# A change to a kernel

A Trainium2 kernel in raw Bass. Each change is traced through the code before it is run; then its result is given, and at the end why.

## The inputs

From the reference program:

~~~python
kernel_name = 'mk_macaron_d2_jaxref_r8_5c5668'
~~~

The reference program's inputs, by name, type and shape:

~~~text
L0_attn_x: float32 [4, 512, 128]
L0_attn_W_q: float32 [1024, 128]
L0_attn_W_k: float32 [1024, 128]
L0_attn_W_v: float32 [1024, 128]
L0_attn_W_o: float32 [128, 1024]
L0_ffn_Wg: float32 [128, 8]
L0_ffn_bg: float32 [8]
L0_ffn_W1: float32 [8, 128, 512]
L0_ffn_b1: float32 [8, 512]
L0_ffn_W2: float32 [8, 512, 128]
L0_ffn_b2: float32 [8, 128]
L1_attn_W_Q: float32 [128, 128]
L1_attn_W_K: float32 [128, 128]
L1_attn_W_V: float32 [128, 128]
L1_attn_W_K_prime: float32 [128, 128]
L1_attn_W_O: float32 [128, 128]
L1_attn_alpha: float32 []
L1_ffn_Wqkv: float32 [6, 128, 3072]
L1_ffn_q_scale: float32 [6, 64]
L1_ffn_k_scale: float32 [6, 64]
L1_ffn_Wo: float32 [6, 1024, 128]
L1_ffn_ln_g: float32 [6, 128]
L1_ffn_ln_b: float32 [6, 128]
L1_ffn_W1: float32 [6, 128, 682]
L1_ffn_b1: float32 [6, 682]
L1_ffn_W2: float32 [6, 341, 128]
L1_ffn_b2: float32 [6, 128]
~~~

## The kernel

This version passes the check below. Parts that the changes do not touch are left out, as marked.

~~~python
from contextlib import ExitStack
import numpy as np
import concourse.bass as bass
from concourse import mybir
ALU = mybir.AluOpType
ACT = mybir.ActivationFunctionType
AX_X = mybir.AxisListType.X
F32 = mybir.dt.float32
BF16 = mybir.dt.bfloat16
P = 128
D = 128
SEQS, T = 4, 512
TILES = T // P
NTOK = SEQS * T
LN_EPS = 1e-5
EXPERTS, HID = 8, 512
HBLK = HID // P
LIN_HEADS, LIN_DK = 16, 64
DEPTH, HEADS, DH, WINDOW = 6, 16, 64, 32
INNER = HEADS * DH
# ... lines 21 to 23 left out
FF = int(D * 4 * 2 / 3)
FBLK = -(-FF // P)
# ... lines 26 to 58 left out
    def sem(name):
        used.append(nc.alloc_semaphore(f"{stage}_{name}"))
        return used[-1]
    return sem
def layernorm_block(nc, M, src, dst, name, shifted=None, full=None):
    WIDE = 32
    with ExitStack() as ctx:
        sem = stage_semaphores(nc, ctx, name)
        sb = lambda n, s: ctx.enter_context(nc.sbuf_tensor(f"{name}_{n}", s, F32))
        mean_full, centred, squared, var_full, step, rstd_full, out_ready, opened = (
            sem(n) for n in ("mean_full", "centred", "squared", "var_full", "step", "rstd_full", "out_ready", "opened"))
        sq = sb("sq", [P, SEQS, T])
        var, rstd, tmp = (sb(n, [P, SEQS * TILES]) for n in ("var", "rstd", "tmp"))
# ... lines 72 to 96 left out
        if full is not None:
# ... lines 98 to 104 left out
            def _(pool):
                pool.wait_ge(M.full_loaded, 16 * M.full_dmas)
                pool.tensor_scalar(M.f_other[:, :], M.sel[:, SUM_ROW:SUM_ROW + 1], -1.0, 1.0, ALU.mult, ALU.add).then_inc(M.f_folded, 1)
                pool.tensor_scalar(M.f_coefs[:, 1:2], M.alpha[:, :], -1.0, 1.0, ALU.mult, ALU.add).then_inc(M.f_folded, 1)
# ... lines 109 to 113 left out
                pool.tensor_tensor(M.f_coefs[:, :], M.f_coefs[:, :], M.f_other[:, :].broadcast_to([P, 2]), ALU.mult).then_inc(M.f_folded, 1)
                pool.wait_ge(M.f_folded, 4)
                pool.tensor_tensor(M.f_coefs[:, :], M.f_coefs[:, :], M.sel[:, SUM_ROW:SUM_ROW + 1].broadcast_to([P, 2]),
                                   ALU.add).then_inc(M.f_prepared, 1)
# ... lines 118 to 125 left out
        def _(act):
            for s in range(SEQS):
                act.wait_ge(centred, s + 1)
                act.activation(sq[:, s, :], dst[:, seq(s)], ACT.Square).then_inc(squared, 1)
        @block.vector
        def _(dve):
            for s in range(SEQS):
                dve.wait_ge(mean_full, s + 1)
                dve.tensor_tensor(dst[:, seq(s)], src[:, seq(s)], MEAN[s], ALU.subtract).then_inc(centred, 1)
            dve.wait_ge(var_full, 1)
# ... lines 136 to 147 left out
def expert_block(nc, M, W, name, layers):
# ... lines 149 to 153 left out
    with ExitStack() as ctx:
        sem = stage_semaphores(nc, ctx, name)
        sb = lambda n, s, d=F32: ctx.enter_context(nc.sbuf_tensor(f"{name}_{n}", s, d))
# ... lines 157 to 168 left out
        halves = sb("halves", [P, 2, 2, INNER])
# ... lines 170 to 178 left out
        spread = sb("spread", [P, 2, NTOK])
# ... lines 180 to 256 left out
        def _(act):
# ... lines 258 to 269 left out
            for s in range(SEQS):
                act.wait_ge(logits_full, s + 1)
                act.activation(prob[:, seq(s)], ACC[s][0:EXPERTS, :], ACT.Sigmoid, bias=M.bg[:, :]).then_inc(prob_ready, 1)
            for i in range(UNITS):
# ... lines 274 to 277 left out
                act.activation(hid[:, i % HELD, :], HB[i % 4], ACT.Relu,
                               bias=M.b1[:, e * HBLK + k:e * HBLK + k + 1]).then_inc(relu_done, 1)
# ... lines 280 to 282 left out
        def _(pool):
            def rest_of_tokens(s):
                pool.wait_ge(x_cut, s + 1)
                pool.tensor_tensor(x_lo[:, seq(s)], M.xh[:, seq(s)], x_bits[:, seq(s)], ALU.subtract).then_inc(x_split, 1)
            def rest_of_weights(e):
# ... lines 288 to 290 left out
                pool.tensor_tensor(w_lo[:, e % 2, :], w1[:, e % 2, :], w_bits[:, :], ALU.subtract).then_inc(w_split, 1)
# ... lines 292 to 294 left out
            def rest_of_chunk(c):
                pool.wait_ge(chunk_cut, c + 1)
                pool.tensor_tensor(halves[:, c % 2, 1, :], raw[:, c % 2, :], halves[:, c % 2, 0, :],
                                   ALU.subtract).then_inc(chunk_split, 1)
            def store_chunk(c):
                L, k = CHUNKS[c]
                pool.wait_ge(chunk_split, c + 1)
                pool.dma_start(M.parted[L, :, k, :, :], halves[:, c % 2, :, :]).then_inc(chunk_stored[c % 2], 16)
# ... lines 303 to 319 left out
        def _(dve):
# ... lines 321 to 359 left out
            for s in range(SEQS):
                dve.wait_ge(second_done, UNITS - (SEQS - 1 - s) * HBLK)
                dve.scalar_tensor_tensor(out=M.x[:, seq(s)], in0=ACC[s], scalar=0.5, in1=M.x[:, seq(s)],
                                         op0=ALU.mult, op1=ALU.add).then_inc(x_updated, 1)
def linear_attention_block(nc, M):
    with ExitStack() as ctx:
        sem = stage_semaphores(nc, ctx, "lin")
        sb = lambda n, s, d=F32: ctx.enter_context(nc.sbuf_tensor(f"lin_{n}", s, d))
# ... lines 368 to 382 left out
        def _(pe):
# ... lines 384 to 398 left out
            for s in range(SEQS):
                pe.wait_ge(copied_qk, s + 1)
                for i in range(TILES):
                    mm = pe.transpose(B[s][:, i * P:(i + 1) * P], M.xh[:, (s * TILES + i) * P:(s * TILES + i + 1) * P],
                                      M.ident[:, :])
# ... lines 404 to 440 left out
        def _(dve):
# ... lines 442 to 452 left out
            for s in range(SEQS):
                dve.wait_ge(out_full, s + 1)
                dve.tensor_tensor(M.x[:, s * T:(s + 1) * T], M.x[:, s * T:(s + 1) * T], B[s][:, :],
                                  ALU.add).then_inc(x_updated, 1)
def local_transformer_block(nc, M, W, name):
# ... lines 458 to 460 left out
    with ExitStack() as ctx:
        sem = stage_semaphores(nc, ctx, name)
        sb = lambda n, s, d=F32: ctx.enter_context(nc.sbuf_tensor(f"{name}_{n}", s, d))
# ... lines 464 to 466 left out
        qT_ready, kT_ready, outT_ready, q_squared, k_squared, exp_done, v_ready, pt_ready = (
            sem(n) for n in ("qT_ready", "kT_ready", "outT_ready", "q_squared", "k_squared", "exp_done", "v_ready",
                             "pt_ready"))
        q_rotated, z_attn, max_ready, e_ready, k_rotated, p_summed, recip_ready, p_ready = (
            sem(n) for n in ("q_rotated", "z_attn", "max_ready", "e_ready", "k_rotated", "p_summed", "recip_ready", "p_ready"))
        q_added, q_ready, k_added, k_ready = (
            sem(n) for n in ("q_added", "q_ready", "k_added", "k_ready"))
# ... lines 474 to 485 stand in the diff
        gate_bias_loaded, lin_bias_loaded, norm_loaded = (
            sem(n) for n in ("gate_bias_loaded", "lin_bias_loaded", "norm_loaded"))
# ... lines 488 to 490 left out
        pe_passed, pool_passed, sp_passed = (sem(n) for n in ("pe_passed", "pool_passed", "sp_passed"))
        zs = M.zs
# ... lines 493 to 497 left out
        w2 = sb("w2", [P, FBLK * D])
        vec = sb("vec", [P, 2 * FBLK + 3])
# ... lines 500 to 509 left out
        V2 = sb("V2", [P, KEPT, TILES, T])
        negmax, total, recip = (sb(n, [P, HEADS]) for n in ("negmax", "total", "recip"))
# ... lines 512 to 519 stand in the diff
        def weights(L, k):
            return w_hl[:, (3 * L + PLACE[k]) % SLOTS, :, :]
        pair = lambda b: M.psum[:, b:b + 2, :].rearrange("p a n -> p (a n)")
        WB, XB, YB, FB, ZB = 0, 2, 4, 6, 7
# ... lines 524 to 527 left out
        spread_heads = lambda a, n: a.rearrange("p (c q o) -> p c q o", c=2, o=1).broadcast_to([P, 2, PAIRS, n])
        def upto(L, t, m=1):
            return L * (TS * m) + (t + 1 + CREDIT) * m
        def upto_seq(L, s, m=1):
            return L * (SEQS * m) + (s + 1 + CREDIT) * m
# ... lines 533 to 535 left out
        def lasts(t):
            return t % TILES == TILES - 1
        @block.sync
        def _(sp):
            def load_scales(L):
                sp.dma_start(scales[:, :, :],
                             W["scales"][ds(L, 1), :].broadcast_to([P, 4 * DH]).rearrange("p (a d) -> p a d", d=DH)
# ... lines 543 to 550 left out
            def load_vec(L, a, b, loaded):
                sp.dma_start(vec[:, a:b], W["vec"][ds(L, 1), :, a:b].rearrange("o p n -> p (o n)")).then_inc(loaded, 16)
            def load_values(L, t):
                i, b = t % TILES, (L * TS + t) % KEPT
                sp.wait_ge(v_ready, upto(L, t))
# ... lines 556 to 562 left out
            def refill(L, n):
                if n == 2:
                    sp.wait_ge(y_full, upto(L, -1))
                    sp.sem_inc(sp_passed, 1)
                    load_wo(L)
                if n == 5:
                    sp.wait_ge(xn_ready, upto_seq(L, -1))
                    sp.sem_inc(sp_passed, 1)
                    load_vec(L, 2 * FBLK + 1, 2 * FBLK + 3, norm_loaded)
                if n == 7:
                    sp.wait_ge(gelu_done, upto_seq(L, -1, FBLK))
                    sp.sem_inc(sp_passed, 1)
                    load_vec(L, FBLK + 1, 2 * FBLK + 1, gate_bias_loaded)
                if n == 8:
                    sp.wait_ge(lin_full, upto_seq(L, -1, FBLK))
                    sp.sem_inc(sp_passed, 1)
                    load_w1(L)
                    sp.wait_ge(ffn_full, upto_seq(L, -1))
                    sp.sem_inc(sp_passed, 1)
                    load_w2(L)
                    sp.wait_ge(z_ffn, upto_seq(L, -1))
                    sp.sem_inc(sp_passed, 1)
                    load_vec(L, 0, FBLK + 1, lin_bias_loaded)
            def step(L, n, live, later):
# ... lines 587 to 589 left out
                if n == 1 and live(n):
                    sp.wait_ge(tables_ready, L * 4 + 4)
                    sp.sem_inc(sp_passed, 1)
# ... lines 593 to 595 left out
            load_vec(0, 2 * FBLK + 1, 2 * FBLK + 3, norm_loaded)
            load_vec(0, FBLK + 1, 2 * FBLK + 1, gate_bias_loaded)
            load_w1(0)
            load_w2(0)
            load_vec(0, 0, FBLK + 1, lin_bias_loaded)
# ... lines 601 to 611 left out
        def _(pe):
# ... lines 613 to 626 left out
            def project_k(L, t, full):
# ... lines 628 to 632 left out
                if full:
                    pe.wait_ge(pt_ready, upto(L, t - 3))
                else:
                    pe.wait_ge(k_rotated, upto(L, t - 1))
                    pe.wait_ge(kT_ready, upto(L, t - 2))
                project(XB, L, t, 1, k_full)
            def project_v(L, t, full):
# ... lines 640 to 643 left out
                else:
                    pe.wait_ge(v_ready, upto(L, t - 1))
                project(YB, L, t, 2, v_full)
            def project_q(L, t, full):
                if t == 0:
                    pe.wait_ge(wq_loaded, L * 32 + 32)
                if full:
                    pe.wait_ge(outT_ready, upto(L, t - 3))
# ... lines 652 to 654 left out
            def turn_k(L, t, follows):
# ... lines 656 to 658 left out
                else:
                    pe.wait_ge(pt_ready, upto(L, t - 2))
                turn(XB, qk_k, tk_full)
            def turn_q(L, t, follows):
                pe.wait_ge(q_ready, upto(L, t))
                if follows:
                    pe.wait_ge(v_ready, upto(L, t + 1))
# ... lines 666 to 668 left out
            def scores(L, t):
                i = t % TILES
                pe.wait_ge(qT_ready, upto(L, t))
                for c in range(2):
                    pe.matmul(M.bank[YB + c], M.ident16[:, :],
                              M.mask[:, int(i > 0), :].rearrange("p (o k) -> p o k", o=1).broadcast_to([P, PAIRS, 2 * WINDOW]),
                              start=True, stop=False, skip_group_check=True)
                pe.wait_ge(kT_ready, upto(L, t))
                pe.sem_inc(pe_passed, 1)
# ... lines 678 to 684 left out
            def turn_probs(L, t, follows):
                pe.wait_ge(p_ready, upto(L, t))
                if follows:
                    pe.wait_ge(kT_ready, upto(L, t + 1))
                else:
                    pe.wait_ge(pt_ready, upto(L, t - 1))
                turn(XB, prob, pt_full)
            def values(L, t, follows):
# ... lines 693 to 695 left out
                else:
                    pe.wait_ge(outT_ready, upto(L, t - 1))
                pe.wait_ge(v2_loaded[i], v2_count(L, t))
                pe.wait_ge(pt_ready, upto(L, t))
                pe.sem_inc(pe_passed, 1)
# ... lines 701 to 709 left out
            def output(L, t):
                i, s = t % TILES, t // TILES
                if t == 0:
# ... lines 713 to 749 stand in the diff
                    if t == TILES - 1:
                        pe.wait_ge(w1_loaded, L * 16 + 16)
                    pe.wait_ge(xn_ready, upto_seq(L, s))
                else:
                    pe.wait_ge(gelu_done, upto_seq(L, s, FBLK) - (FBLK - k))
                pe.matmul(M.bank[FB][0:blk(k), :], w1[:, FF + k * P:FF + k * P + blk(k)], xn[:, :],
                          start=True, stop=True).then_inc(gate_full, 1)
            def lin(L, t, k, newest):
                s = t // TILES
                if k == 0:
                    pe.wait_ge(z_attn, upto(L, newest))
                elif k == 1:
                    pe.wait_ge(hid_ready, upto_seq(L, s, FBLK) - 2)
                    pe.wait_ge(z_attn, upto(L, newest))
                else:
                    pe.wait_ge(gelu_done, upto_seq(L, s, FBLK))
                bank = FB if k == 2 else ZB
                pe.matmul(M.bank[bank][0:blk(k), :], w1[:, k * P:k * P + blk(k)], xn[:, :],
                          start=True, stop=True).then_inc(lin_full, 1)
# ... lines 769 to 776 stand in the diff
                                   start=(k == 0), stop=(k == FBLK - 1))
                mm.then_inc(ffn_full, 1)
            def step(L, n, live):
                newest = n - 4 if live(n - 4) else -1
                if live(n):
                    project_k(L, n, live(n - 3))
                if live(n - 4):
# ... lines 784 to 798 stand in the diff
                    turn_k(L, n - 1, live(n))
                    turn_q(L, n - 1, live(n))
                if live(n - 7) and lasts(n - 7):
                    lin(L, n - 7, 0, newest)
                if live(n - 6) and lasts(n - 6):
                    gate(L, n - 6, 0)
# ... lines 805 to 815 stand in the diff
                    scores(L, n - 1)
            pe.wait_ge(cleared, 3)
            for n in range(TS):
                step(0, n, lambda t: t >= 0)
            for L in range(1, DEPTH):
                for n in range(TS):
                    step(L, n, lambda t: True)
            for n in range(9):
# ... lines 824 to 830 stand in the diff
                act.wait_ge(z_cut, L * SEQS + s + 1)
                if L * SEQS + s >= 2:
                    act.wait_ge(q_full, upto(L, (s - 1) * TILES - 1))
                act.activation(z_hi[:, s % 2, :], z_bits[:, :], ACT.Copy).then_inc(z_high, 1)
            def square_q(L, t):
                act.wait_ge(q_full, upto(L, t))
                act.wait_ge(k_totalled, upto(L, t))
                act.activation(sq[:, :], W_, ACT.Square).then_inc(q_squared, 1)
            def square_k(L, t):
                act.wait_ge(k_full, upto(L, t))
                act.wait_ge(q_totalled, upto(L, t - 1))
                act.activation(sq[:, :], X_, ACT.Square).then_inc(k_squared, 1)
            def copy_v(L, t):
# ... lines 844 to 847 left out
                act.activation(V[:, (L * TS + t) % KEPT, :, :].rearrange("p c n -> p (c n)"), Y_, ACT.Copy).then_inc(v_ready, 1)
            def copy_q(L, t):
                act.wait_ge(tq_full, upto(L, t))
                act.activation(qT[:, :, :].rearrange("p q n -> p (q n)"), Y_, ACT.Copy).then_inc(qT_ready, 1)
            def copy_k(L, t):
                i = t % TILES
                act.wait_ge(tk_full, upto(L, t))
                act.activation(kT[:, :, WINDOW + i * P:WINDOW + (i + 1) * P], X_.rearrange("p (q n) -> p q n", n=P),
                               ACT.Copy).then_inc(kT_ready, 1)
            def copy_out(L, t):
                act.wait_ge(pv_full, upto(L, t))
                act.activation(outT[:, :, :, :].rearrange("p c m n -> p (c m n)"), W_, ACT.Copy).then_inc(outT_ready, 1)
            def exponential(L, t):
                act.wait_ge(e_ready, upto(L, t))
                flat = prob[:, :, :, :].rearrange("p q c k -> p (q c k)")
                act.activation(flat, flat, ACT.Exp).then_inc(exp_done, 1)
# ... lines 864 to 877 stand in the diff
                    act.wait_ge(gate_bias_loaded, L * 16 + 16)
                act.wait_ge(gate_full, upto_seq(L, t // TILES, FBLK) - (FBLK - 1 - k))
                act.activation(gg[0:blk(k), k, :], M.bank[FB][0:blk(k), :], ACT.Gelu,
                               bias=vec[0:blk(k), FBLK + 1 + k:FBLK + 2 + k]).then_inc(gelu_done, 1)
# ... lines 882 to 889 stand in the diff
                    square_k(L, n)
                if live(n - 2):
                    exponential(L, n - 2)
                if live(n - 3):
                    copy_out(L, n - 3)
                if live(n - 7) and lasts(n - 7):
# ... lines 896 to 901 stand in the diff
                if live(n - 6) and lasts(n - 6):
                    affine(L, n - 6)
                if live(n - 1):
# ... lines 905 to 916 left out
            for n in range(9):
                step(DEPTH, n, lambda t: t < 0)
# ... lines 919 to 925 stand in the diff
            def load_part(L, k, h, loaded):
                pool.dma_start(weights(L, k)[:, h, :], M.parted[L, :, k, h, :]).then_inc(loaded, 16)
# ... lines 928 to 937 left out
            def root(L, t):
                step = L * (TS * 9) + t * 9
                pool.wait_ge(guess_ready, upto(L, t))
# ... lines 941 to 944 left out
                pool.sem_inc(pool_passed, 1)
                pool.tensor_scalar(ru[:, :], rt[:, :], 0.375, -1.25, ALU.mult, ALU.add).then_inc(root_step, 1)
# ... lines 947 to 949 left out
                pool.sem_inc(pool_passed, 1)
                pool.tensor_scalar(ru[:, :], ru[:, :], 1.875, None, ALU.add).then_inc(root_step, 1)
# ... lines 952 to 958 left out
                pool.sem_inc(pool_passed, 1)
                pool.tensor_scalar(rt[:, :], rt[:, :], -0.5, 1.5, ALU.mult, ALU.add).then_inc(root_step, 1)
                pool.wait_ge(root_step, step + 9)
                pool.tensor_tensor(rn[:, :], rn[:, :], rt[:, :], ALU.mult).then_inc(root_ready, 1)
            def total_of(L, t, rotated, rc, rs, added):
                pool.wait_ge(rotated, upto(L, t))
                pool.tensor_tensor(rc, rc, rs[:, :], ALU.add).then_inc(added, 1)
# ... lines 966 to 971 left out
            def rest_of_tokens(L, s):
# ... lines 973 to 975 left out
                pool.tensor_tensor(z_lo[:, s % 2, :], zs[:, s, 0:T], z_bits[:, :], ALU.subtract).then_inc(z_split, 1)
# ... lines 977 to 980 left out
            def factors(L, first):
                if first == 2:
                    pool.wait_ge(scales_loaded, L * 16 + 16)
                for a in range(first, first + 2):
                    pool.tensor_tensor(rot[:, a, :, :], M.tables[:, a, :, :],
                                       scales[:, a, :].rearrange("p (o d) -> p o d", o=1).broadcast_to([P, TILES, DH]),
# ... lines 987 to 1004 stand in the diff
                if n in (3, 5) and L + 1 < DEPTH:
                    pool.wait_ge(k_full, upto(L, -1))
# ... lines 1007 to 1029 left out
                if live(n - 5) and lasts(n - 5):
# ... lines 1031 to 1036 left out
                    step(L, n, lambda t: True)
            for n in range(5):
                step(DEPTH, n, lambda t: t < 0)
# ... lines 1040 to 1046 stand in the diff
                dve.wait_ge(scales_loaded, 16)
                for a in (2, 3, 0, 1):
                    dve.tensor_tensor(rot[:, a, :, :], M.tables[:, a, :, :],
                                      scales[:, a, :].rearrange("p (o d) -> p o d", o=1).broadcast_to([P, TILES, DH]),
                                      ALU.mult).then_inc(tables_ready, 1)
            def cut_tokens(L, s):
                dve.wait_ge(z_ffn, upto_seq(L, s - SEQS))
# ... lines 1054 to 1056 left out
                dve.tensor_scalar(z_bits[:, :].bitcast(I32), zs[:, s, 0:T].bitcast(I32), LOW_BITS, None,
                                  ALU.bitwise_and).then_inc(z_cut, 1)
            def by_cosine(L, t, c, squared, bank, rc, ready, before):
                dve.wait_ge(squared, upto(L, t))
                dve.wait_ge(ready, upto(L, t - before))
                dve.tensor_tensor(heads(rc), heads(bank),
                                  rot[:, c, t % TILES, :].rearrange("p (o d) -> p o d", o=1).broadcast_to([P, HEADS, DH]),
                                  ALU.mult)
            def total_squares(L, t, a, totalled):
                dve.tensor_reduce(ssq[:, a:a + HEADS], heads(sq[:, :]), AX_X, ALU.add).then_inc(totalled, 1)
            def floored(L, t):
                dve.wait_ge(k_totalled, upto(L, t))
                dve.wait_ge(q_totalled, upto(L, t))
                dve.tensor_scalar(ssq[:, :], ssq[:, :], 1e-24, None, ALU.max).then_inc(floor_ready, 1)
            def guess(L, t):
                dve.wait_ge(floor_ready, upto(L, t))
                dve.tensor_scalar(rn[:, :].bitcast(I32), ssq[:, :].bitcast(I32), -0.5, float(0x5F3759DF), ALU.mult,
                                  ALU.add).then_inc(guess_ready, 1)
            def by_sine(L, t, c, bank, rs, rotated):
                dve.tensor_tensor(
                    rs[:, :].rearrange("p (h a d) -> p h a d", a=2, d=DH // 2),
                    bank.rearrange("p (h a d) -> p h a d", a=2, d=DH // 2)[:, :, ::-1, :],
                    rot[:, c, t % TILES, :].rearrange("p (o a d) -> p o a d", o=1, a=2).broadcast_to([P, HEADS, 2, DH // 2]),
# ... lines 1080 to 1084 left out
            def subtract(L, t):
                dve.wait_ge(max_ready, upto(L, t))
                dve.tensor_tensor(pair_major(prob[:, :, :, :]), by_pair(Y_), spread_heads(negmax[:, :], 2 * WINDOW),
                                  ALU.add).then_inc(e_ready, 1)
            def sum_probs(L, t):
                dve.wait_ge(exp_done, upto(L, t))
                dve.tensor_reduce(total[:, :].rearrange("p (c q) -> p c q", c=2), pair_major(prob[:, :, :, :]), AX_X,
                                  ALU.add).then_inc(p_summed, 1)
# ... lines 1093 to 1095 left out
            def add_attention(L, t):
                s, i = t // TILES % SEQS, t % TILES
                dve.wait_ge(y_full, upto(L, t))
                dve.tensor_tensor(zs[0:64, s, i * P:(i + 1) * P], zs[0:64, s, i * P:(i + 1) * P],
# ... lines 1100 to 1115 stand in the diff
                dve.wait_ge(lin_full, upto_seq(L, t // TILES, FBLK) - (FBLK - 1 - k))
                bank = FB if k == 2 else ZB
                dve.scalar_tensor_tensor(out=gg[0:blk(k), k, :], in0=M.bank[bank][0:blk(k), :], scalar=vec[0:blk(k), k:k + 1],
                                         in1=gg[0:blk(k), k, :], op0=ALU.add, op1=ALU.mult).then_inc(hid_ready, 1)
            def add_ffn(L, t):
                s = t // TILES
                r = s % SEQS
                dve.wait_ge(ffn_full, upto_seq(L, s))
                dve.scalar_tensor_tensor(out=zs[0:64, r, 0:T], in0=M.bank[ZB][0:64, :],
                                         scalar=vec[0:64, FBLK:FBLK + 1], in1=zs[0:64, r, 0:T],
                                         op0=ALU.add, op1=ALU.add)
                dve.scalar_tensor_tensor(out=zs[64:P, r, 1:T + 1], in0=M.bank[ZB][64:P, :],
                                         scalar=vec[64:P, FBLK:FBLK + 1], in1=zs[64:P, r, 1:T + 1],
                                         op0=ALU.add, op1=ALU.add).then_inc(z_ffn, 1)
                if L * SEQS + s >= (DEPTH - 1) * SEQS:
                    x_out = M.x[:, r * T:(r + 1) * T]
                    dve.wait_ge(z_ffn, upto_seq(L, s))
                    dve.scalar_tensor_tensor(out=x_out[0:64], in0=zs[0:64, r, 0:T], scalar=0.5, in1=x_out[0:64],
                                             op0=ALU.mult, op1=ALU.add)
                    dve.scalar_tensor_tensor(out=x_out[64:P], in0=zs[64:P, r, 1:T + 1], scalar=0.5, in1=x_out[64:P],
                                             op0=ALU.mult, op1=ALU.add).then_inc(x_added, 1)
            def step(L, n, live):
                if live(n):
# ... lines 1139 to 1142 left out
                    by_cosine(L, n, 2, k_squared, X_, rc_k[:, n % 2, :], k_ready, 2)
# ... lines 1144 to 1147 left out
                        dve.wait_ge(k_added, L * TS + n)
                    by_sine(L, n, 3, X_, rs_k, k_rotated)
                if live(n - 9) and lasts(n - 9):
# ... lines 1151 to 1163 stand in the diff
                    if n == 0:
                        dve.wait_ge(tables_ready, L * 4 + 4)
                    by_cosine(L, n, 0, q_squared, W_, rc_q[:, :], q_ready, 1)
# ... lines 1167 to 1174 stand in the diff
                if live(n - 9) and lasts(n - 9):
                    add_ffn(L, n - 9)
                if live(n):
                    by_sine(L, n, 1, W_, rs_q, q_rotated)
                if live(n - 1):
                    maximum(L, n - 1)
                    subtract(L, n - 1)
# ... lines 1182 to 1193 left out
def full_tensors(nc, ctx, M):
    sb = lambda n, s: ctx.enter_context(nc.sbuf_tensor(f"full_{n}", s, F32))
    sem = lambda n: ctx.enter_context(nc.semaphore(f"early_{n}"))
    M.f_coefs, M.f_other = sb("coefs", [P, 2]), sb("other", [P, 1])
    M.f_wqkk = sb("wqkk", [P, 3, 4 * P])
    M.f_wv, M.f_wo = sb("wv", [P, D]), sb("wo", [P, 4 * D])
    M.f_lowest = sb("lowest", [P, 2, TILES, P])
    M.f_V = sb("V", [P, 2, TILES, AH, 32])
    M.f_loaded, M.f_prepared, M.f_folded = (sem(n) for n in ("loaded", "prepared", "folded"))
def full_attention_block(nc, M):
# ... lines 1204 to 1208 left out
    SETS, KEPT = 4, 4
    HI, SELECTED, SIGNS = 3 * AD, 0, 2
    with ExitStack() as ctx:
        sem = stage_semaphores(nc, ctx, "full")
        sb = lambda n, s, d=F32: ctx.enter_context(nc.sbuf_tensor(f"full_{n}", s, d))
# ... lines 1214 to 1239 left out
        def value_step(K):
            u, k = at(K, VALUES)
            return (u, k // 8, k % 8 // 2) if u is not None and k % 2 == 0 else (None, None, None)
        a_nth, b_nth = {}, {}
        for K in range(FIRST, LAST + 1):
            u, k = at(K, 0)
            if u is not None:
                a_nth["max", u, k] = len(a_nth)
            for name, offset in (("turn", TURN), ("sums", SUMS), ("back", BACK), ("out", OUT)):
                if begins(K, offset) is not None:
                    a_nth[name, begins(K, offset)] = len(a_nth)
            u, k = at(K, LATER)
            if u is not None:
# ... lines 1253 to 1351 left out
        def _(act):
            for K in range(FIRST, LAST + 1):
                u, j = at(K, LATER)
                if u is not None:
                    for e in range(2):
                        y, kb, r = j // 8, j % 8 // 2, 2 * (1 - j % 2) + e
                        n, done = b_nth["exp", u, j, e], values_count(u, y, kb) - SETS
                        if done > 0 and j % 2 == 0 and e == 0:
                            act.wait_ge(values_done, done)
# ... lines 1361 to 1368 left out
                for y in range(3):
                    u = begins(K, PROJECT + 2 * y)
                    if u is not None:
# ... lines 1372 to 1378 left out
                        else:
                            act.activation(plain[:, m % 2, :], B[B_BANKS[n % 3]], ACT.Identity,
                                           bias=M.sel[:, SELECTED + y - 1:SELECTED + y]).then_inc(b_free, 1)
                u, y, kb = value_step(K - 1)
                if u is not None and kb == TILES - 1:
# ... lines 1384 to 1386 left out
                    act.activation(raw[:, y, :], B[PV], ACT.Identity, scale=coefs[:, y:y + 1]).then_inc(values_out, 1)
        @block.gpsimd
        def _(pool):
            for K in range(FIRST, LAST + 1):
                for y in range(3):
                    u = begins(K, PROJECT + 2 * y)
                    if u:
# ... lines 1394 to 1400 left out
                        pool.tensor_tensor(qkk[:, u % KEPT, y, :], high[:, m % 2, :], rest[:, m % 2, :],
                                           ALU.add).then_inc(split_ready, 1)
# ... lines 1403 to 1409 left out
                if u is not None:
                    pool.wait_ge(a_free, a_nth["back", u] + 1)
                    pool.tensor_tensor(mixed[:, :], part[:, 0, :], part[:, 1, :], ALU.add).then_inc(mixed_ready, 1)
        @block.vector
        def _(dve):
            for K in range(FIRST, LAST + 1):
# ... lines 1416 to 1422 left out
                for y in range(3):
                    u = begins(K, PROJECT + 2 * y + 1)
                    if u is not None:
# ... lines 1426 to 1431 left out
                        if u == 0:
# ... lines 1433 to 1437 left out
                            dve.tensor_tensor(qkk[:, u % KEPT, y, :], high[:, m % 2, :], rest[:, m % 2, :],
                                              ALU.add).then_inc(split_ready, 1)
                u = begins(K, CUT)
                if u is not None:
# ... lines 1442 to 1448 left out
                    dve.tensor_tensor(bottom, least[:, u % 2, :, :, :], top, ALU.subtract).then_inc(low_ready, 1)
                u = begins(K, TURN)
                if u is not None:
                    n = a_nth["turn", u]
                    dve.wait_ge(a_full, n + 1)
                    dve.tensor_tensor(shifted[:, u % 2, :], qkk[:, u % KEPT, 0, :], B[A_PAIRS[n % 2][0]], ALU.add).then_inc(a_free, 1)
# ... lines 1455 to 1470 left out
                if u is not None:
                    n, s = a_nth["out", u], u // 4
                    dve.wait_ge(a_full, n + 1)
                    dve.tensor_tensor(M.x[:, s * T:(s + 1) * T], M.x[:, s * T:(s + 1) * T], B[A_PAIRS[n % 2][0]],
                                      ALU.add).then_inc(a_free, 1)
def program(nc, A, out):
    M = Shared()
    with ExitStack() as ctx:
        sb = lambda n, s, d=F32: ctx.enter_context(nc.sbuf_tensor(n, s, d))
        sem = lambda n: ctx.enter_context(nc.semaphore(n))
        M.psum = ctx.enter_context(nc.psum_tensor("psum", [P, 8, 512], F32))
        M.bank = [M.psum[:, b, :] for b in range(8)]
        M.x = sb("x", [P, NTOK])
        M.zs = sb("zs", [P, SEQS, T + 2])
        M.ident = sb("ident", [P, P])
        M.ident16 = sb("ident16", [P, P], BF16)
        M.mean_w = sb("mean_w", [P, P])
        M.tables = sb("tables", [P, 4, TILES, DH])
        mask32 = sb("mask32", [P, 2, 2 * WINDOW])
        M.mask = sb("mask", [P, 2, 2 * WINDOW], BF16)
        M.sel = sb("sel", [P, 5])
        M.alpha = sb("alpha", [P, 1])
        M.parted = nc.dram_tensor("parted", (DEPTH, P, 3, 2, INNER), F32).ap()
        x_loaded, const_loaded, consts = sem("x_loaded"), sem("const_loaded"), sem("consts")
        M.moe_loaded, M.lin_loaded, M.full_loaded, stored = (
            sem("moe_loaded"), sem("lin_loaded"), sem("full_loaded"), sem("stored"))
        early = ctx.enter_context(ExitStack())
        M.xh = early.enter_context(nc.sbuf_tensor("xh_early", [P, NTOK], F32))
        with ExitStack() as moe:
# ... lines 1500 to 1509 left out
            with nc.Block() as block:
                @block.sync
                def _(sp):
                    for s in range(SEQS):
                        sp.dma_start(M.x[:, s * T:(s + 1) * T], A["xT"][:, s * T:(s + 1) * T]).then_inc(x_loaded, 16)
                    sp.dma_start(M.ident[:, :], A["ident"]).then_inc(const_loaded, 16)
# ... lines 1516 to 1522 left out
                    sp.dma_start(M.alpha[:, :], A["alpha"].broadcast_to([P, 1])).then_inc(M.full_loaded, 16)
                    sp.wait_ge(x_loaded, 16 * SEQS)
                @block.vector
                def _(dve):
                    dve.memset(M.mean_w[:, :], 1.0 / D).then_inc(consts, 1)
                    dve.wait_ge(const_loaded, 48)
                    dve.tensor_copy(M.ident16[:, :], M.ident[:, :]).then_inc(consts, 1)
# ... lines 1530 to 1554 left out
def rotary_constants():
# ... lines 1556 to 1562 left out
    scale = np.power(base[None, :], power[:, None]).astype(f)
# ... lines 1564 to 1583 left out
    I = {k: np.asarray(v) for k, v in I.items()}
# ... lines 1585 to 1631 left out
~~~

## The check

Each version is built for the chip and then run in the instruction-level simulator with its race detector on. The run must end, and the outputs must be finite and agree with the reference within bounds. A version can fail by a data race, a semaphore race, a deadlock, NaN or inf, wrong values, a read of memory that it has not written, or a refusal by the build. The simulator fills memory that was never written with NaN and refuses most reads of bytes that still belong to an earlier tile.

## Change 1, to the kernel above

~~~diff
--- before.py
+++ after.py
@@ -474,12 +474,12 @@
         q_totalled, k_totalled, floor_ready, guess_ready, root_step = (
             sem(n) for n in ("q_totalled", "k_totalled", "floor_ready", "guess_ready", "root_step"))
         root_ready = sem("root_ready")
-        mean_full, var_full, spread_full, gate_full, lin_full, ffn_full = (
-            sem(n) for n in ("mean_full", "var_full", "spread_full", "gate_full", "lin_full", "ffn_full"))
-        xc_squared, xn_ready, gelu_done = (sem(n) for n in ("xc_squared", "xn_ready", "gelu_done"))
-        centred, var_ready, xn_scaled, hid_ready, z_ffn = (
-            sem(n) for n in ("centred", "var_ready", "xn_scaled", "hid_ready", "z_ffn"))
-        rstd_step, rstd_ready = sem("rstd_step"), sem("rstd_ready")
+        rows_full, back_full, gate_full, lin_full, ffn_full = (
+            sem(n) for n in ("rows_full", "back_full", "gate_full", "lin_full", "ffn_full"))
+        rows_normed, xn_ready, gelu_done = (sem(n) for n in ("rows_normed", "xn_ready", "gelu_done"))
+        row_stats, stats_ready, hid_ready, z_ffn = (
+            sem(n) for n in ("row_stats", "stats_ready", "hid_ready", "z_ffn"))
+        rstd_step, norm_ready = sem("rstd_step"), sem("norm_ready")
         v2_loaded = [sem(f"v2_loaded_{i}") for i in range(TILES)]
         wq_loaded, wk_loaded, wv_loaded, wo_loaded, w1_loaded, w2_loaded, scales_loaded = (
             sem(n) for n in ("wq_loaded", "wk_loaded", "wv_loaded", "wo_loaded", "w1_loaded", "w2_loaded", "scales_loaded"))
@@ -512,8 +512,9 @@
         prob = sb("prob", [P, PAIRS, 2, 2 * WINDOW])
         PT = sb("PT", [P, PAIRS, P])
         outT = sb("outT", [P, 2, PAIRS // 2, P])
-        xc, sqf, xn = sb("xc", [P, T]), sb("sqf", [P, T]), sb("xn", [P, T])
-        var, rstd, vt = (sb(n, [P, TILES]) for n in ("var", "rstd", "vt"))
+        rows, xn = sb("rows", [P, TILES, D]), sb("xn", [P, T])
+        halves, stats = sb("halves", [P, TILES, 6]), sb("stats", [P, TILES, 2])
+        var, rstd, vt, lift = (sb(n, [P, TILES]) for n in ("var", "rstd", "vt", "lift"))
         gg = sb("gg", [P, FBLK, T])
         block = ctx.enter_context(nc.Block())
         SLOTS, PLACE = 6, {1: 0, 2: 1, 0: 2}
@@ -713,37 +714,34 @@
                     pe.wait_ge(wo_loaded, L * 16 + 16)
                 pe.wait_ge(outT_ready, upto(L, t))
                 if i == 0:
-                    pe.wait_ge(centred, upto_seq(L, s - 1))
+                    pe.wait_ge(hid_ready, upto_seq(L, s - 2, FBLK) - 1)
                 elif i == 1:
-                    pe.wait_ge(var_ready, upto_seq(L, s - 1))
                     pe.wait_ge(z_ffn, upto_seq(L, s - 2))
                 elif i == 2:
-                    pe.wait_ge(z_attn, upto(L, t - 1))
+                    pe.wait_ge(xn_ready, upto_seq(L, s - 1))
                 else:
                     pe.wait_ge(hid_ready, upto_seq(L, s - 1, FBLK) - 2)
+                pe.wait_ge(z_attn, upto(L, t - 1))
+                pe.sem_inc(pe_passed, 1)
                 for p in range(PAIRS):
                     mm = pe.matmul(M.bank[ZB][:, 0:P], wo[:, p, :], outT[:, p // (PAIRS // 2), p % (PAIRS // 2), :],
                                    start=(p == 0), stop=(p == PAIRS - 1))
                 mm.then_inc(y_full, 1)
-            def mean(L, t):
+            def turn_rows(L, t):
+                s = t // TILES
                 pe.wait_ge(z_attn, upto(L, t))
-                pe.wait_ge(hid_ready, upto_seq(L, t // TILES - 1, FBLK) - 1)
-                pe.matmul(M.bank[ZB], M.mean_w[:, :], zs[:, t // TILES % SEQS, 0:T], start=True, stop=True).then_inc(mean_full, 1)
-            def variance(L, t, newest):
-                pe.wait_ge(xc_squared, upto_seq(L, t // TILES))
-                pe.wait_ge(z_attn, upto(L, newest))
-                for i in range(TILES):
-                    mm = pe.matmul(M.bank[ZB][:, i * P:(i + 1) * P], sqf[:, i * P:(i + 1) * P], M.mean_w[:, :],
-                                   start=True, stop=True)
-                mm.then_inc(var_full, 1)
-            def spread(L, t):
-                s = t // TILES
-                pe.wait_ge(rstd_ready, upto_seq(L, s))
                 pe.wait_ge(hid_ready, upto_seq(L, s - 1, FBLK))
                 for i in range(TILES):
-                    mm = pe.matmul(M.bank[FB][:, i * P:(i + 1) * P], rstd[:, i:i + 1].broadcast_to([P, P]), M.ident[:, :],
-                                   start=True, stop=True)
-                mm.then_inc(spread_full, 1)
+                    mm = pe.transpose(M.bank[FB][:, i * P:(i + 1) * P], zs[:, s % SEQS, i * P:(i + 1) * P], M.ident[:, :])
+                mm.then_inc(rows_full, 1)
+            def turn_back(L, t, newest):
+                pe.wait_ge(rows_normed, upto_seq(L, t // TILES))
+                pe.wait_ge(z_attn, upto(L, newest))
+                pe.wait_ge(z_ffn, upto_seq(L, t // TILES - 1))
+                pe.sem_inc(pe_passed, 1)
+                for i in range(TILES):
+                    mm = pe.transpose(M.bank[ZB][:, i * P:(i + 1) * P], rows[:, i, :], M.ident[:, :])
+                mm.then_inc(back_full, 1)
             def gate(L, t, k):
                 s = t // TILES
                 if k == 0:
@@ -769,8 +767,7 @@
             def last_matmul(L, t, newest):
                 if t == TILES - 1:
                     pe.wait_ge(w2_loaded, L * 16 + 16)
-                if newest is not None:
-                    pe.wait_ge(var_ready, upto_seq(L, newest // TILES))
+                pe.wait_ge(z_attn, upto(L, newest))
                 pe.wait_ge(hid_ready, upto_seq(L, t // TILES, FBLK))
                 for k in range(FBLK):
                     mm = pe.matmul(M.bank[ZB], w2[0:blk(k), k * D:(k + 1) * D], gg[0:blk(k), k, :],
@@ -784,15 +781,15 @@
                     output(L, n - 4)
                 if live(n - 3):
                     values(L, n - 3, live(n - 1))
-                if live(n - 6) and lasts(n - 6):
-                    spread(L, n - 6)
+                if live(n - 5) and lasts(n - 5):
+                    turn_rows(L, n - 5)
                 if live(n - 7) and lasts(n - 7):
                     gate(L, n - 7, 1)
                 if live(n):
                     project_v(L, n, live(n - 2))
                     project_q(L, n, live(n - 3))
-                if live(n - 5) and lasts(n - 5):
-                    variance(L, n - 5, newest)
+                if live(n - 6) and lasts(n - 6):
+                    turn_back(L, n - 6, newest)
                 if live(n - 8) and lasts(n - 8):
                     lin(L, n - 8, 1, newest)
                 if live(n - 1):
@@ -805,11 +802,9 @@
                 if live(n - 8) and lasts(n - 8):
                     lin(L, n - 8, 2, newest)
                 if live(n - 9) and lasts(n - 9):
-                    last_matmul(L, n - 9, n - 5 if live(n - 5) else None)
+                    last_matmul(L, n - 9, newest)
                 if live(n - 7) and lasts(n - 7):
                     gate(L, n - 7, 2)
-                if live(n - 4) and lasts(n - 4):
-                    mean(L, n - 4)
                 if live(n - 2):
                     turn_probs(L, n - 2, live(n - 1))
                 if live(n - 1):
@@ -824,7 +819,7 @@
                 step(DEPTH, n, lambda t: t < 0)
         @block.scalar
         def _(act):
-            for one in (qT_ready, kT_ready, q_squared, k_squared, exp_done, v_ready, pt_ready, outT_ready, xc_squared, xn_ready):
+            for one in (qT_ready, kT_ready, q_squared, k_squared, exp_done, v_ready, pt_ready, outT_ready, rows_normed, xn_ready):
                 act.sem_inc(one, CREDIT)
             act.sem_inc(gelu_done, CREDIT * FBLK)
             def round_tokens(L, s):
@@ -864,14 +859,17 @@
             def copy_probs(L, t):
                 act.wait_ge(pt_full, upto(L, t))
                 act.activation(PT[:, :, :].rearrange("p q n -> p (q n)"), X_, ACT.Copy).then_inc(pt_ready, 1)
-            def square_centred(L, t):
-                act.wait_ge(centred, upto_seq(L, t // TILES))
-                act.activation(sqf[:, :], xc[:, :], ACT.Square).then_inc(xc_squared, 1)
+            def norm_rows(L, t):
+                act.wait_ge(norm_ready, upto_seq(L, t // TILES))
+                for i in range(TILES):
+                    done = act.activation(rows[:, i, :], M.bank[FB][:, i * P:(i + 1) * P], ACT.Identity,
+                                          scale=rstd[:, i:i + 1], bias=lift[:, i:i + 1])
+                done.then_inc(rows_normed, 1)
             def affine(L, t):
                 if t == TILES - 1:
                     act.wait_ge(norm_loaded, L * 16 + 16)
-                act.wait_ge(xn_scaled, upto_seq(L, t // TILES))
-                act.activation(xn[:, :], xn[:, :], ACT.Identity, scale=vec[:, 2 * FBLK + 1:2 * FBLK + 2],
+                act.wait_ge(back_full, upto_seq(L, t // TILES))
+                act.activation(xn[:, :], M.bank[ZB], ACT.Identity, scale=vec[:, 2 * FBLK + 1:2 * FBLK + 2],
                                bias=vec[:, 2 * FBLK + 2:2 * FBLK + 3]).then_inc(xn_ready, 1)
             def gelu(L, t, k):
                 if k == 0 and t == TILES - 1:
@@ -882,8 +880,6 @@
             def step(L, n, live):
                 if live(n - 3):
                     copy_probs(L, n - 3)
-                if live(n - 5) and lasts(n - 5):
-                    square_centred(L, n - 5)
                 if live(n - 7) and lasts(n - 7):
                     gelu(L, n - 7, 0)
                 if live(n):
@@ -896,6 +892,8 @@
                     gelu(L, n - 7, 1)
                 if live(n - 8) and lasts(n - 8):
                     gelu(L, n - 8, 2)
+                if live(n - 6) and lasts(n - 6):
+                    norm_rows(L, n - 6)
                 if live(n):
                     copy_v(L, n)
                     square_q(L, n)
@@ -919,7 +917,7 @@
         @block.gpsimd
         def _(pool):
             for one in (tq_full, tk_full, q_full, k_full, v_full, y_full, s_full, pt_full, pv_full, q_ready, k_ready,
-                        mean_full, var_full, spread_full, ffn_full, rstd_ready):
+                        rows_full, back_full, ffn_full, norm_ready):
                 pool.sem_inc(one, CREDIT)
             pool.sem_inc(gate_full, CREDIT * FBLK)
             pool.sem_inc(lin_full, CREDIT * FBLK)
@@ -987,18 +985,24 @@
                                        ALU.mult).then_inc(tables_ready, 1)
             def deviation(L, t):
                 s = t // TILES
-                step = L * (SEQS * 4) + s * 4
-                pool.wait_ge(var_ready, upto_seq(L, s))
+                step = L * (SEQS * 7) + s * 7
+                pool.wait_ge(stats_ready, upto_seq(L, s))
+                pool.tensor_scalar(var[:, :], stats[:, :, 1], LN_EPS, None, ALU.add).then_inc(rstd_step, 1)
+                pool.tensor_scalar(lift[:, :], stats[:, :, 0], -1.0, None, ALU.mult).then_inc(rstd_step, 1)
+                pool.wait_ge(rstd_step, step + 2)
+                pool.sem_inc(pool_passed, 1)
                 pool.tensor_tensor(rstd[:, :], var[:, :], minus_half[:, 0:TILES], ALU.pow).then_inc(rstd_step, 1)
-                pool.wait_ge(rstd_step, step + 1)
+                pool.wait_ge(rstd_step, step + 3)
                 pool.tensor_tensor(vt[:, :], rstd[:, :], rstd[:, :], ALU.mult).then_inc(rstd_step, 1)
-                pool.wait_ge(rstd_step, step + 2)
+                pool.wait_ge(rstd_step, step + 4)
                 pool.tensor_tensor(vt[:, :], vt[:, :], var[:, :], ALU.mult).then_inc(rstd_step, 1)
-                pool.wait_ge(rstd_step, step + 3)
+                pool.wait_ge(rstd_step, step + 5)
                 pool.sem_inc(pool_passed, 1)
                 pool.tensor_scalar(vt[:, :], vt[:, :], -0.5, 1.5, ALU.mult, ALU.add).then_inc(rstd_step, 1)
-                pool.wait_ge(rstd_step, step + 4)
-                pool.tensor_tensor(rstd[:, :], rstd[:, :], vt[:, :], ALU.mult).then_inc(rstd_ready, 1)
+                pool.wait_ge(rstd_step, step + 6)
+                pool.tensor_tensor(rstd[:, :], rstd[:, :], vt[:, :], ALU.mult).then_inc(rstd_step, 1)
+                pool.wait_ge(rstd_step, step + 7)
+                pool.tensor_tensor(lift[:, :], lift[:, :], rstd[:, :], ALU.mult).then_inc(norm_ready, 1)
             def step(L, n, live):
                 if live(n - 1):
                     root(L, n - 1)
@@ -1040,7 +1044,7 @@
         @block.vector
         def _(dve):
             for one in (q_rotated, z_attn, max_ready, e_ready, k_rotated, p_summed, recip_ready, p_ready, q_totalled, k_totalled,
-                        floor_ready, guess_ready, centred, var_ready, xn_scaled, z_ffn):
+                        floor_ready, guess_ready, stats_ready, z_ffn):
                 dve.sem_inc(one, CREDIT)
             dve.sem_inc(hid_ready, CREDIT * FBLK)
             def factors():
@@ -1100,16 +1104,15 @@
                                   M.bank[ZB][0:64, 0:P], ALU.add)
                 dve.tensor_tensor(zs[64:P, s, i * P + 1:(i + 1) * P + 1], zs[64:P, s, i * P + 1:(i + 1) * P + 1],
                                   M.bank[ZB][64:P, 0:P], ALU.add).then_inc(z_attn, 1)
-            def centre(L, t):
+            def row_statistics(L, t):
                 s = t // TILES
-                dve.wait_ge(mean_full, upto_seq(L, s))
-                dve.tensor_tensor(xc[:, :], zs[:, s % SEQS, 0:T], M.bank[ZB], ALU.subtract).then_inc(centred, 1)
-            def take_variance(L, t):
-                dve.wait_ge(var_full, upto_seq(L, t // TILES))
-                dve.tensor_scalar(var[:, :], M.bank[ZB].rearrange("p (i n) -> p i n", n=P)[:, :, 0], LN_EPS, None, ALU.add).then_inc(var_ready, 1)
-            def rescale(L, t):
-                dve.wait_ge(spread_full, upto_seq(L, t // TILES))
-                dve.tensor_tensor(xn[:, :], xc[:, :], M.bank[FB], ALU.mult).then_inc(xn_scaled, 1)
+                dve.wait_ge(rows_full, upto_seq(L, s))
+                for i in range(TILES):
+                    dve.bn_stats(halves[:, i, :], M.bank[FB][:, i * P:(i + 1) * P]).then_inc(row_stats, 1)
+                for i in range(TILES):
+                    dve.wait_ge(row_stats, (L * SEQS + s) * TILES + i + 1)
+                    mv = dve.bn_aggr(stats[:, i, :], halves[:, i, :])
+                mv.then_inc(stats_ready, 1)
             def hidden(L, t, k):
                 if k == 0 and t == TILES - 1:
                     dve.wait_ge(lin_bias_loaded, L * 16 + 16)
@@ -1151,13 +1154,11 @@
                     hidden(L, n - 9, 2)
                 if live(n - 4):
                     add_attention(L, n - 4)
-                if live(n - 6) and lasts(n - 6):
-                    rescale(L, n - 6)
                 if live(n - 2):
                     sum_probs(L, n - 2)
                     invert(L, n - 2)
                 if live(n - 5) and lasts(n - 5):
-                    take_variance(L, n - 5)
+                    row_statistics(L, n - 5)
                 if live(n - 8) and lasts(n - 8):
                     hidden(L, n - 8, 1)
                 if live(n):
@@ -1167,8 +1168,6 @@
                     total_squares(L, n, 0, q_totalled)
                 if live(n - 7) and lasts(n - 7):
                     hidden(L, n - 7, 0)
-                if live(n - 4) and lasts(n - 4):
-                    centre(L, n - 4)
                 if live(n):
                     floored(L, n)
                     guess(L, n)
~~~

### Trace

1. The hunks in order.
 - Semaphores: `mean_full, var_full, spread_full, xc_squared, centred, var_ready, xn_scaled, rstd_ready` become `rows_full, back_full, rows_normed, row_stats, stats_ready, norm_ready`.
 - SBUF: `xc, sqf` go; `rows [P,4,128]`, `halves [P,4,6]`, `stats [P,4,2]`, `lift [P,4]` come.
 - PE: `output` gets new guards on bank ZB=7; `turn_rows` writes FB=6; `turn_back` writes ZB; `last_matmul` gets a new guard; step order changes.
 - ACT: credits, `norm_rows`, `affine` out of ZB, step order.
 - Pool: credits, `deviation` with 7 steps.
 - DVE: credits, `row_statistics`; `centre`, `take_variance` and `rescale` go.

2. Space and names. Old 3 x 2048 B plus small; new 2 x 2048 B plus 96 + 32 + 16 B more. It shrinks. `row_stats` and `rstd_step` alone have no credit, and their waits contain no CREDIT. `rows_full, back_full, norm_ready` are credited by Pool, `rows_normed` by ACT, `stats_ready` by DVE, and their waits use `upto_seq`. This matches.

3. Timetable, with l the last tile of sequence s (l=4s+3). PE step l+5: `turn_rows(s)`. Step l+6: `turn_back(s)`, `gate 0`. Step l+7: `gate 1`, `lin 0`, `gate 2`. Step l+8: `lin 1`, `lin 2`. Step l+9: `last_matmul`. `output(n-4)` opens each step, after `project_k`.

4. ZB write order and readers. Does each writer wait for the previous reader?
 - l+5: `output` i=0 of s+1 follows `lin 1` of s-1 (step l+4). It waits `hid_ready, upto_seq(L, s - 2, FBLK) - 1` in its own numbering, the first two hidden blocks of s-1. Closed.
 - l+5: `last_matmul(s-1)` follows that output and waits `z_attn` of newest plus all of `hid_ready`.
 - l+6: `output` i=1 follows `last_matmul(s-1)` and waits its `z_ffn`. Then `turn_back(s)` waits `z_attn` newest and `z_ffn` of s-1.
 - l+7: `output` i=2 follows `turn_back(s)`, whose reader is ACT `affine`; it waits `xn_ready(s)`. Then `lin 0` waits `z_attn`.
 - l+8: `output` i=3 follows `lin 0`; it waits `hid_ready ... - 2`. `lin 1` waits the same and `z_attn`.
 All also wait `z_attn(t-1)`. ZB is guarded in the steady state.

5. Drain, L=6. Outputs stop after n=3. `last_matmul(-5)` at n=4 waits all hidden of s=-2, the reader of `lin 1`. `turn_back(-1)` at n=5 waits `z_ffn, upto_seq(6,-2)`, the `add_ffn` of n=4, so it does not overwrite an unread bank. `lin 0(-1)` at n=6 has no xn wait of its own, with no output between. Can it overwrite ZB while `affine` reads? `gate 0` at n=5 on the same PE queue waited `xn_ready(-1)`. Closed. `last_matmul(-1)` at n=8 has newest=-1, `upto(6,-1)` = 96+CREDIT, reachable.

6. Start, L=0. `output` t=0 waits `hid_ready` for (-2+1+CREDIT)*3-1, below the CREDIT*3 credit. `turn_rows(3)` at n=8 waits `hid_ready` of s=-1, exactly the credit. No stall. A credit cannot stand in for an increment of s=0, since `upto_seq(0,0)` is CREDIT+1.

7. FB. `turn_rows(s)` at l+5 follows `lin 2(s-1)` at l+4, whose reader is `hidden 2`; `pe.wait_ge(hid_ready, upto_seq(L, s - 1, FBLK))` covers all three. DVE `bn_stats` reads FB, then ACT `norm_rows` reads it. Can these meet in one bank? ACT waits `norm_ready`, which follows `stats_ready`, attached to the last `bn_aggr`, itself behind the four `row_stats` waits. Ordered. `gate 0` writes FB after `xn_ready(s)`, behind `back_full` and `rows_normed`.

8. DVE waits. `row_stats` target (L*4+s)*4+i+1: first sequence 1..4, L=3 s=2 gives 57..60, last (L=6, s=-1) 93..96. 24 sequences x 4 = 96. Each `bn_aggr` waits for its own `bn_stats`. The four `bn_aggr` write disjoint pairs; the queue is in order and the last one carries the increment.

9. Pool chain. Two increments, wait +2; `pow` 3; `vt` 4; `vt` 5; scalar form 6; `rstd` 7; then `lift` increments `norm_ready`. Stride `L * (SEQS * 7) + s * 7` matches seven increments. L=6, s=-1: base 161, end 168 = 24x7. Every producer is waited for before its reader. No Pool operand lies in PSUM. Pool drain runs n=0..4 and `deviation(-1)` falls on n=4, included.

10. Reuse of buffers. `stats`, `var`, `rstd`, `lift`, `rows` for s+1: all start behind `rows_full(s+1)`, which is behind all `hid_ready(s)`, behind `lin_full`, `gelu_done`, `gate_full`, `xn_ready(s)`, `back_full(s)`, `rows_normed(s)`, `norm_ready(s)`. So Pool reads of `stats`, ACT reads of `rstd` and `lift`, and PE reads of `rows` are over. `xn` for s+1 is also behind `lin_full(s)` complete. `zs` is read by `turn_rows` after `z_attn(t)`; `add_ffn(s)` comes after that same chain.

11. Deadlock. At PE step l+5 `turn_rows(s)` needs `hidden 2(s-1)`, in DVE step l+5, ahead of `add_attention` and `row_statistics`; its inputs are from PE step l+4 and `gelu 2`. The visible DVE work ahead needs only `project_k` of that step, which PE issued first. At l+6 ACT `norm_rows` sits before `copy_v(n)`; PE issued `project_v` and `project_q` before `turn_back` and needs `copy_v` only in `turn_q`. `affine` needs `back_full`, already issuable. `gate 0` follows. `output` i=2 waits an `affine` of the previous step. No cycle. The left-out lines at the head of the DVE step are not visible in full.

12. Values. Columns of `zs` 0:T transposed give tokens on partitions and 128 features on the free dim, so `bn_aggr` yields mean at 0 and variance at 1 (layout not stated by the Trainium skill). `rows = x*rstd - mean*rstd`; the transpose back gives `xn`, and `affine` applies weight and bias per feature. Same formula as before. Column 0 of the upper half was also read by the old mean matmul.

13. Legality. fp32 transposes with `M.ident` into fp32 PSUM are one bank each, 4 x 512 B; the skill's PSUM page says packed transposes in one bank are harmless, since nothing accumulates. ACT reads PSUM with [P,1] scale and bias. `bn_stats` has one PSUM input of 128 elements and a 6-wide output. Each looks allowed.

14. Weighing. No fault found. The riskiest new access is ACT `affine` reading ZB between outputs, closed by `pe.wait_ge(xn_ready, upto_seq(L, s - 1))` at i=2 and, in the drain, by `gate 0`. Residual risk is in unseen lines and builder handling of the statistics instructions. The forecast is a pass.

Verdict before the run: it passes the check (chance of passing: 87 in 100).

### Result

The version passed the check. It also gave the right result on a Trainium2 chip.

## Why change 1 passed

A near version failed with a data race:

~~~text
PsumBankConflict: PSUM bank conflict (core 0): PE WRITE(psum) and the earlier DVE READ(psum) both use PSUM bank 7, partitions 0-31, and nothing orders them: the earlier instruction is DVE instruction #2095 and engine PE is only synchronized with DVE instructions through #2094.
[cut]
~~~

From that version to this one:

~~~diff
--- before.py
+++ after.py
@@ -738,4 +738,6 @@
                 pe.wait_ge(rows_normed, upto_seq(L, t // TILES))
                 pe.wait_ge(z_attn, upto(L, newest))
+                pe.wait_ge(z_ffn, upto_seq(L, t // TILES - 1))
+                pe.sem_inc(pe_passed, 1)
                 for i in range(TILES):
                     mm = pe.transpose(M.bank[ZB][:, i * P:(i + 1) * P], rows[:, i, :], M.ident[:, :])
~~~

The weakest place is the drain. `turn_back` writes `M.bank[ZB]` (bank 7) on PE while DVE `add_ffn` of the previous sequence reads it.

In steady running, `output` at i == 1 waits `z_ffn` for that sequence first, and the newest `z_attn` is a later DVE instruction than that `add_ffn`. At L = 6, n = 5 there is no `output`, and newest = -1, so `z_attn` is already met after n = 3. `add_ffn(6, -5)` runs at n = 4, after `row_statistics(6, -1)` of the same DVE step. `rows_normed` traces back only to that step's last `bn_aggr`. The added `pe.wait_ge(z_ffn, upto_seq(L, t // TILES - 1))` covers the gap.

The near version lacked that line. Its message shows PE ordered with DVE only through #2094 while #2095 reads bank 7. The message names no functions; likely #2094 is that `bn_aggr` and #2095 the first `add_ffn` instruction.

The deciding rule comes from the message and the PSUM page: two engines on one bank and quadrant need an order between them. The second added line, `pe.sem_inc(pe_passed, 1)`, accesses no bank and no wait on it is printed; its role alone was not run.

The trace in hindsight. Step 5 decided it: it took `turn_back(-1)` at n = 5 of the drain and closed it with `z_ffn, upto_seq(6,-2)`, the `add_ffn` of n = 4. Step 14 ranks `affine` reading ZB as the riskiest access, but the near version broke at the case of step 5. Steps 12 and 13 guessed at the output layout and legality of `bn_stats` and `bn_aggr`; the pass and the right result on the chip settle both for this shape. Step 11 rested partly on left-out lines at the head of the DVE step; the run ended, so no deadlock there.

To carry over. When a pipelined kernel's writer of a shared PSUM bank is moved or replaced, check its waits in the drain too, where stages that carried the ordering no longer run and a wait on the newest tile is already met.
